# A change to a kernel

A Trainium2 kernel in Tile for eight cores. Each change is traced through the code before it is run; then its result is given, and at the end why.

## The inputs

From the reference program:

~~~python
kernel_name = 'mk_macaron_d1_jaxref_r8_f08bbd'
~~~

The reference program's inputs, by name, type and shape, before any split over the cores:

~~~text
L0_attn_x: bfloat16 [16, 256, 256]
L0_attn_Wq: bfloat16 [2048, 256]
L0_attn_Wk: bfloat16 [512, 256]
L0_attn_Wv: bfloat16 [512, 256]
L0_attn_Wo: bfloat16 [256, 2048]
L0_attn_qn_w: bfloat16 [128]
L0_attn_kn_w: bfloat16 [128]
L0_ffn_gate_w: bfloat16 [256, 768]
L0_ffn_up_w: bfloat16 [256, 768]
L0_ffn_down_w: bfloat16 [768, 256]
L0_ffn_gate_scale: bfloat16 [768]
L0_ffn_up_scale: bfloat16 [768]
L0_ffn_down_scale: bfloat16 [256]
~~~

## The kernel

This version passes the check below. Parts that the changes do not touch are left out, as marked.

~~~python
import numpy as np
import ml_dtypes
import concourse.bass as bass
import concourse.tile as tile
from concourse import mybir
BF = mybir.dt.bfloat16
F32 = mybir.dt.float32
ALU = mybir.AluOpType
ACT = mybir.ActivationFunctionType
PSUM = bass.MemoryType.PSUM
D = 256
T = 256
HD = 128
NH = 16
NKV = 4
I = 768
# ... lines 17 to 21 left out
def _tables():
    inv = 1.0 / 10000.0 ** (np.arange(0, HD, 2, dtype=np.float32) / HD)
    fr = np.arange(T, dtype=np.float32)[:, None] * inv[None, :]
    emb = np.concatenate([fr, fr], axis=-1)
    cs = np.stack([np.cos(emb).T, np.sin(emb).T], axis=1)
    ident = np.eye(HD, dtype=np.float32)
    rot = np.zeros((HD, HD), np.float32)
    for e in range(64):
        rot[e + 64, e] = -1.0
        rot[e, e + 64] = 1.0
    p = np.arange(128)[:, None]
    q = np.arange(64)[None, :]
    m = ((p >= q) & (p <= q + 64)).astype(np.float32)
    m0 = (p <= q).astype(np.float32)
    mask = np.stack([m0, m, m, m], axis=1)
    neg = np.ascontiguousarray((mask.transpose(2, 1, 0) - 1.0) * 1e30)
    b = ml_dtypes.bfloat16
    return (cs.astype(np.float32), np.stack([ident, rot, -rot], axis=1).astype(b), mask.astype(b), neg.astype(b))
def kernel(tc, ins, outs):
    nc = tc.nc
    V, S, G, PE, SP = nc.vector, nc.scalar, nc.gpsimd, nc.tensor, nc.sync
    x, Wq, Wk, Wv, Wo = (ins["L0_attn_" + n] for n in ("x", "Wq", "Wk", "Wv", "Wo"))
    out = outs[0]
    csn, cmn, mkn, ngn = _tables()
    cs_d = nc.inline_tensor(csn, name="cs_tab")
    cm_d = nc.inline_tensor(cmn, name="cm_tab")
    mk_d = nc.inline_tensor(mkn, name="mk_tab")
    ng_d = nc.inline_tensor(ngn, name="ng_tab")
    from contextlib import ExitStack
    es = ExitStack()
    with es:
        cp = es.enter_context(tc.tile_pool(name="const", bufs=1))
        wp = es.enter_context(tc.tile_pool(name="wts", bufs=1))
        tp = es.enter_context(tc.tile_pool(name="tmp", bufs=2))
        pp = es.enter_context(tc.tile_pool(name="ps", bufs=5, space=PSUM))
        ET = mybir.EngineType
        es.enter_context(tc.manual_schedule(engines={ET.PE, ET.Activation, ET.DVE, ET.Pool, ET.SP}))
        def mm_bank(shape, dt=F32):
            return pp.tile(shape, dt, name="mm")
        xt = cp.tile([128, 4, D], BF, name="xt")
        xsrc = x.rearrange("b (t p) d -> b p t d", p=128)
        cm = cp.tile([128, 3, 128], BF, name="cm")
        ident = cm[:, 0, :]
        gu = wp.tile([128, 2, 2, 2, 384], BF, name="gu", tag="rx2")
        gsrc = ins["L0_ffn_gate_w"].rearrange("(k p) (f i) -> f p k i", p=128, f=2)
        usrc = ins["L0_ffn_up_w"].rearrange("(k p) (f i) -> f p k i", p=128, f=2)
        dw = wp.tile([128, NIT, D], BF, name="dw")
        wqn = wp.tile([128, 24, D], BF, name="wqn", tag="rx0")
        won = wp.tile([128, 2, NH * HD], BF, name="won", tag="rx1")
        wqs = Wq.rearrange("(t p) d -> p t d", p=128)
        SP.dma_start(out=xt[:, 0:2], in_=xsrc[0])
        S.dma_start(out=cm[:], in_=cm_d[:])
        SP.dma_start(out=gu[:, 0, 0], in_=gsrc[0])
        S.dma_start(out=gu[:, 0, 1], in_=usrc[0])
        SP.dma_start(out=xt[:, 2:4], in_=xsrc[1])
        S.dma_start(out=gu[:, 1, 0], in_=gsrc[1])
        SP.dma_start(out=gu[:, 1, 1], in_=usrc[1])
        S.dma_start(out=wqn[:, 16:20], in_=Wk.rearrange("(t p) d -> p t d", p=128))
        SP.dma_start(out=dw[:], in_=ins["L0_ffn_down_w"].rearrange("(t p) d -> p t d", p=128))
        S.dma_start(out=wqn[:, 20:24], in_=Wv.rearrange("(t p) d -> p t d", p=128))
        for i in range(4):
            (SP if i % 2 else S).dma_start(out=wqn[:, 4 * i:4 * i + 4], in_=wqs[:, 4 * i:4 * i + 4])
        for t in range(2):
            SP.dma_start(out=won[:, t], in_=Wo.rearrange("(t p) d -> t p d", p=128)[t])
        sml = cp.tile([128, 14], BF, name="sml")
        with nc.allow_non_contiguous_dma(reason="small"):
            G.dma_start(out=sml[:, 0:6], in_=ins["L0_ffn_gate_scale"].rearrange("(t p) -> p t", p=128))
            G.dma_start(out=sml[:, 6:12], in_=ins["L0_ffn_up_scale"].rearrange("(t p) -> p t", p=128))
            G.dma_start(out=sml[:, 12:13], in_=ins["L0_attn_qn_w"].rearrange("(p o) -> p o", o=1))
            G.dma_start(out=sml[:, 13:14], in_=ins["L0_attn_kn_w"].rearrange("(p o) -> p o", o=1))
        mhalf = cp.tile([128, 4], F32, name="mhalf")
        G.memset(mhalf[:], -0.5)
        eps_rms = cp.tile([128, 1], F32, name="eps_rms")
        V.memset(eps_rms[:], RMS_EPS)
        ones = cp.tile([128, 32], BF, name="ones")
        V.memset(ones[:], 1.0)
        def copy(eng, dst, src):
            if eng is S:
                S.copy(dst, src)
            else:
                eng.tensor_copy(out=dst, in_=src)
        class LN:
# ... lines 104 to 112 stand in the diff
                V.bn_aggr(out=self.mv[:, j], in_=st[:])
            def rstd(self):
                V.tensor_scalar(out=self.ve[:], in0=self.mv[:, :, 1], scalar1=LN_EPS, scalar2=None, op0=ALU.add)
                G.tensor_tensor(out=self.rs[:], in0=self.ve[:], in1=mhalf[:, 0:len(self.tts)], op=ALU.pow)
            def norm(self, again=False):
                if not again:
                    self.xn = [tp.tile([128, D], BF, name="xn", bufs=6) for _ in self.tts]
# ... lines 120 to 135 stand in the diff
        def quant_gu(f):
            src = gu[:, f].rearrange("p i k c -> p (i k c)")
            dst = guq[:, f].rearrange("p i k c -> p (i k c)")
            c = quant_c(src, 1536)
            t = tp.tile([128, 1536], BF, name="qt", bufs=2)
            V.tensor_tensor(out=t[:], in0=src, in1=c[:], op=ALU.add)
            G.tensor_tensor(out=dst[:, 768:], in0=t[:, 768:], in1=c[:, 768:], op=ALU.subtract)
            V.tensor_tensor(out=dst[:, 0:768], in0=t[:, 0:768], in1=c[:, 0:768], op=ALU.subtract)
        wqT = wp.tile([128, 2, 24, 128], BF, name="wqT")
        def transpose_w(t4, eng):
            ps = mm_bank([128, 2, 4, 128], BF)
            for k in range(2):
                for i in range(4):
                    PE.transpose(ps[:, k, i], wqn[:, t4 * 4 + i, k * 128:(k + 1) * 128], ident)
            copy(eng, wqT[:, :, t4 * 4:t4 * 4 + 4], ps[:])
        woT = wp.tile([128, NH, D], BF, name="woT")
        def transpose_wo(h4, eng):
            ps = mm_bank([128, 4, 2, 128], BF)
            for hh in range(4):
                for t in range(2):
                    PE.transpose(ps[:, hh, t], won[:, t, (4 * h4 + hh) * 128:(4 * h4 + hh + 1) * 128], ident)
            copy(eng, woT[:, 4 * h4:4 * h4 + 4], ps[:].rearrange("p h t c -> p h (t c)"))
        class FFN:
            def __init__(self, srcT, res, dst):
# ... lines 160 to 173 stand in the diff
            def down_mm(self, j):
                self.po[j] = po = pp.tile([128, D], F32, name="o", bufs=3)
                for it in range(NIT):
                    PE.matmul(po[:], self.fT[:, it, j * 128:(j + 1) * 128], dwq[:, it], start=it == 0, stop=it == NIT - 1)
            def down_add(self, j):
                V.tensor_tensor(out=self.dst[j], in0=self.po[j][:], in1=self.res[:, j], op=ALU.add)
        xnT1 = cp.tile([128, 2, 512], BF, name="xnT1")
        l0 = LN(xt, (0, 1), xnT1, 0)
        l1 = LN(xt, (2, 3), xnT1, 256)
        S.preload_act_table_set("silu_and_others")
        l0.stats(0)
        l0.stats(1)
        l0.rstd()
        quant_gu(0)
        l0.norm()
        l0.transpose(S)
# ... lines 190 to 198 stand in the diff
        dsb = cp.tile([128, D], BF, name="dsb")
        G.dma_start(out=dsb[:], in_=ins["L0_ffn_down_scale"][:].partition_broadcast(128))
        cs = cp.tile([128, 2, T], F32, name="cs")
        G.dma_start(out=cs[:], in_=cs_d[:])
        mask = cp.tile([128, 4, 64], BF, name="mask")
        G.dma_start(out=mask[:], in_=mk_d[:])
        dq0 = wp.tile([128, NIT * D], BF, name="dq0", tag="rx3")
        dsh = cp.tile([128, D], BF, name="dsh")
        dwq = wp.tile([128, NIT, D], BF, name="dwq")
        dwf = dw[:].rearrange("p a d -> p (a d)")
        dc = quant_c(dwf, NIT * D)
        dt = tp.tile([128, NIT * D], BF, name="qt", bufs=2)
        x1 = cp.tile([128, 4, D], F32, name="x1")
        x2 = cp.tile([128, 4, D], F32, name="x2")
        f0 = FFN(xnT1[:, :, 0:256], xt[:, 0:2], [x1[:, j] for j in (0, 1)])
        f1 = FFN(xnT1[:, :, 256:512], xt[:, 2:4], [x1[:, j] for j in (2, 3)])
        transpose_w(4, S)
        for it in range(3):
            f0.gate_up(it)
        G.tensor_tensor(out=dt[:, 768:], in0=dwf[:, 768:], in1=dc[:, 768:], op=ALU.add)
        G.tensor_tensor(out=dq0[:, 768:], in0=dt[:, 768:], in1=dc[:, 768:], op=ALU.subtract)
        V.tensor_tensor(out=dt[:, 0:768], in0=dwf[:, 0:768], in1=dc[:, 0:768], op=ALU.add)
        V.tensor_tensor(out=dq0[:, 0:768], in0=dt[:, 0:768], in1=dc[:, 0:768], op=ALU.subtract)
        l1.transpose(S)
        for it in range(3, 6):
            f0.gate_up(it)
        transpose_w(5, S)
        V.tensor_scalar(out=dsh[:], in0=dsb[:], scalar1=0.5, scalar2=None, op0=ALU.mult)
        V.tensor_tensor(out=dwq[:], in0=dq0[:].rearrange("p (a d) -> p a d", d=D), in1=dsh[:].unsqueeze(1).to_broadcast([128, NIT, D]), op=ALU.mult)
        for it in range(3):
            f1.gate_up(it)
        f0.down(0)
        xTs, khs, vts, cTs = [], [], [], []
        KEY0 = (0, 0, 64, 128)
        VT = (0, 0, 1, 2)
        for b in range(2):
            khs.append(cp.tile([128, 2, 4, T], BF, name="kh%d" % b))
            xTs.append(cp.tile([128, 2, T], BF, name="xT%d" % b))
            vts.append(cp.tile([128, 3, 512], BF, name="vt%d" % b))
            cTs.append(cp.tile([128, NH, T], BF, name="cT%d" % b))
        w1 = cp.tile([128, 2], F32, name="w1")
        V.tensor_scalar(out=w1[:, 0:1], in0=smf[:, 12:13], scalar1=1.0, scalar2=None, op0=ALU.add)
# ... lines 241 to 265 stand in the diff
            G.memset(sel[32 * h:32 * h + 32, h], 1.0 / 32)
        def pe_broadcast(r, n):
            out = []
            for h2 in range(2):
                ps = mm_bank([128, 2, n])
                for hh in range(2):
                    PE.matmul(ps[:, hh], sel[:, 2 * h2 + hh], r[:], start=True, stop=True)
                out.append(ps)
            return out
        esum = cp.tile([128, 8, 2], F32, name="esum")
        rsum = cp.tile([128, 8], F32, name="rsum")
        tiny = cp.tile([128, 1], F32, name="tiny")
        G.memset(tiny[:], 2.0 ** -62)
        flag = cp.tile([1, 1], mybir.dt.int32, name="flag")
        class Bundle:
            def __init__(self, b, g):
                self.b, self.g = b, g
# ... lines 283 to 324 stand in the diff
                    PE.matmul(ps[:, 0], ident, mk[:, 0, g], start=True, stop=False)
# ... lines 326 to 337 stand in the diff
                        j = 2 * j2 + jj
                        for i in range(2):
# ... lines 340 to 375 stand in the diff
            V.scalar_tensor_tensor(out=dst, in0=rsum[:], scalar=2.0 ** 38, in1=esum[:, :, 0], op0=ALU.is_le, op1=ALU.mult)
        def raise_flag(ok):
            ps = pp.tile([32, 8, 8], F32, name="o", bufs=3)
            PE.matmul(ps[:], ones[:], ok, start=True, stop=True)
            cnt = tp.tile([1, 1], F32, name="cnt", bufs=1)
# ... lines 381 to 394 stand in the diff
                        for i in range(2):
                            PE.matmul(ps[:, j], u.m[:, i, h, 64 * j:64 * j + 64], khs[b][:, i, g, KEY0[j]:KEY0[j] + 128], start=i == 0, stop=i == 1)
                    sm = tp.tile([64, 4, 128], F32, name="sm", tag="qt", bufs=2)
                    V.tensor_tensor(out=sm[:], in0=ps[:], in1=neg[:], op=ALU.add)
                    mx = tp.tile([64, 4], F32, name="mx")
                    V.tensor_reduce(out=mx[:], in_=sm[:], axis=mybir.AxisListType.X, op=ALU.max)
                    V.tensor_tensor(out=sm[:], in0=sm[:], in1=mx[:].unsqueeze(2).to_broadcast([64, 4, 128]), op=ALU.subtract)
                    S.activation(out=sm[:], in_=sm[:], func=ACT.Exp)
# ... lines 403 to 409 stand in the diff
                        PE.transpose(pT[:, j], pb[:, j], cm[0:64, 0, 0:64])
                    S.copy(pt[:, :, h], pT[:])
                for j2 in range(2):
                    ps = mm_bank([128, 2, 4, 64])
                    for jj in range(2):
                        j = 2 * j2 + jj
                        PE.matmul(ps[:, jj], vts[b][:, VT[j], g * 128:(g + 1) * 128], pt[:, j], start=True, stop=True)
# ... lines 417 to 483 stand in the diff
        osrc = out.rearrange("(r b) (t p) d -> b t p r d", b=2, p=128)
        every = [wp.tile([128, 8, D + NOK[i]], BF, name="every%d" % i, tag="rx%d" % i) for i in range(4)]
        def gather(cc, i):
            cc.remote_dma_broadcast_einops(every[i][:], xo[i][:], remote_sem=cc.sems[i], repeat="R p f -> S p R f")
        def store(cc, i):
# ... lines 489 to 536 stand in the diff
                g.down(1)
            with collective() as cc:
                for i in range(4):
                    gather(cc, i)
                for i in range(4):
                    store(cc, i)
~~~

## The check

Each version is built for the chip and then run in the instruction-level simulator with its race detector on. The run must end, and the outputs must be finite and agree with the reference within bounds. A version can fail by a data race, a semaphore race, a deadlock, NaN or inf, wrong values, a read of memory that it has not written, or a refusal by the build. The simulator fills memory that was never written with NaN and refuses most reads of bytes that still belong to an earlier tile. Tile gives a tile its slot at its first write; tiles of one tag take their slots in the order in which the code first writes them, while other ready work may be reordered; a deadlock over slots is found when the kernel is built.

## Change 1, to the kernel above

~~~diff
--- before.py
+++ after.py
@@ -104,9 +104,9 @@
             def __init__(self, src, tts, dstT, off):
                 self.src, self.tts, self.dstT, self.off = src, tts, dstT, off
                 n = len(tts)
-                self.mv = tp.tile([128, n, 2], F32, name="mv", bufs=3)
-                self.ve = tp.tile([128, n], F32, name="ve", bufs=3)
-                self.rs = tp.tile([128, n], F32, name="rs", bufs=3)
+                self.mv = tp.tile([128, n, 2], F32, name="mv", bufs=8)
+                self.ve = tp.tile([128, n], F32, name="ve", bufs=8)
+                self.rs = tp.tile([128, n], F32, name="rs", bufs=8)
             def stats(self, j):
                 st = tp.tile([128, 6], F32, name="st", bufs=4)
                 V.bn_stats(out=st[:], in_=self.src[:, self.tts[j]])
@@ -120,16 +120,22 @@
                 for tt, j, xn in zip(self.tts, range(2), self.xn):
                     V.tensor_scalar(out=xn[:], in0=self.src[:, tt], scalar1=self.mv[:, j, 0:1], scalar2=self.rs[:, j:j + 1], op0=ALU.subtract, op1=ALU.mult)
             def transpose(self, eng):
-                ps = mm_bank([128, 2, 2, 128], BF)
-                for j in range(2):
+                self.transpose_mm()
+                self.transpose_copy(eng)
+            def transpose_mm(self):
+                n = len(self.tts)
+                self.ps = ps = mm_bank([128, 2, n, 128], BF)
+                for j in range(n):
                     for k in range(2):
                         PE.transpose(ps[:, k, j], self.xn[j][:, k * 128:(k + 1) * 128], ident)
-                copy(eng, self.dstT[:, :, self.off:self.off + 256].rearrange("p k (j t) -> p k j t", j=2), ps[:])
+            def transpose_copy(self, eng):
+                n = len(self.tts)
+                copy(eng, self.dstT[:, :, self.off:self.off + 128 * n].rearrange("p k (j t) -> p k j t", j=n), self.ps[:])
         U16 = mybir.dt.uint16
         def quant_c(src, n):
-            e = tp.tile([128, n], BF, name="qe", bufs=1)
+            e = tp.tile([128, n], BF, name="qe", tag="m", bufs=3)
             V.tensor_scalar(out=e[:].bitcast(U16), in0=src.bitcast(U16), scalar1=0x7F80, scalar2=None, op0=ALU.bitwise_and)
-            c = tp.tile([128, n], BF, name="qc", bufs=2)
+            c = tp.tile([128, n], BF, name="qc", tag="m", bufs=3)
             V.tensor_scalar(out=c[:], in0=e[:], scalar1=2.0 ** -6, scalar2=24.0, op0=ALU.max, op1=ALU.mult)
             return c
         guq = wp.tile([128, 2, 2, 2, 384], BF, name="guq")
@@ -160,14 +166,15 @@
                 self.srcT, self.res, self.dst = srcT, res, dst
                 self.fT = tp.tile([128, NIT, T], BF, name="fT")
                 self.po = [None, None]
-            def gate_up(self, it):
-                ps = mm_bank([128, 2, T])
+            def gate_up(self, it, j=None):
+                n, lo = (T, 0) if j is None else (128, 128 * j)
+                ps = mm_bank([128, 2, n])
                 for i in range(2):
                     for k in range(2):
-                        PE.matmul(ps[:, i], guq[:, it // 3, i, k, (it % 3) * 128:(it % 3 + 1) * 128], self.srcT[:, k], start=k == 0, stop=k == 1)
-                sg = tp.tile([128, T], BF, name="sg", bufs=3)
+                        PE.matmul(ps[:, i], guq[:, it // 3, i, k, (it % 3) * 128:(it % 3 + 1) * 128], self.srcT[:, k, lo:lo + n], start=k == 0, stop=k == 1)
+                sg = tp.tile([128, n], BF, name="sg%d" % n, bufs=4)
                 S.activation(out=sg[:], in_=ps[:, 0], func=ACT.Silu, scale=gs[:, it:it + 1])
-                V.scalar_tensor_tensor(out=self.fT[:, it], in0=ps[:, 1], scalar=us[:, it:it + 1], in1=sg[:], op0=ALU.mult, op1=ALU.mult)
+                V.scalar_tensor_tensor(out=self.fT[:, it, lo:lo + n], in0=ps[:, 1], scalar=us[:, it:it + 1], in1=sg[:], op0=ALU.mult, op1=ALU.mult)
             def down(self, j):
                 self.down_mm(j)
                 self.down_add(j)
@@ -190,9 +197,9 @@
         l1.stats(0)
         l1.stats(1)
         l1.rstd()
-        quant_gu(1)
         smf = cp.tile([128, 14], F32, name="smf")
         V.tensor_copy(out=smf[:], in_=sml[:])
+        quant_gu(1)
         gs = smf[:, 0:6]
         us = smf[:, 6:12]
         l1.norm()
@@ -241,25 +248,29 @@
         V.tensor_scalar(out=w1[:, 1:2], in0=smf[:, 13:14], scalar1=1.0, scalar2=HD ** -0.5, op0=ALU.add, op1=ALU.mult)
         tabs = cp.tile([128, 2, 2, T], BF, name="tabs")
         l2 = [LN(x1, (2 * b, 2 * b + 1), xTs[b], 0) for b in range(2)]
+        l2[0].stats(0)
         f0.down(1)
-        l2[0].stats(0)
         l2[0].stats(1)
         l2[0].rstd()
         for i in (1, 0):
             G.tensor_scalar(out=tabs[:, i], in0=cs[:], scalar1=w1[:, i:i + 1], scalar2=None, op0=ALU.mult)
         l2[0].norm()
-        for it in range(3, 6):
-            f1.gate_up(it)
+        f1.gate_up(3)
+        f1.gate_up(4)
+        l2[0].transpose_mm()
+        f1.gate_up(5)
         transpose_w(0, S)
-        l2[0].transpose(V)
+        l2[0].transpose_copy(V)
         S.preload_act_table_set("natural_log_exp_and_others")
-        dp = es.enter_context(tc.tile_pool(name="dram", bufs=4, space=bass.MemoryType.DRAM))
-        def row_broadcast(dst, r, n):
+        dp = es.enter_context(tc.tile_pool(name="dram", bufs=12, space=bass.MemoryType.DRAM))
+        def to_dram(r, n):
             d = dp.tile([4, n], BF, name="rd")
             SP.dma_start(out=d[:], in_=r[0:128:32])
+            return d
+        def from_dram(dst, d):
             SP.dma_start(out=dst, in_=d[:].rearrange("h t -> (h t)").partition_broadcast(128))
-        FAST_B = (0, 1, 2, 3, 8, 9)
-        FAST_E = (8, 9)
+        FAST_B = ()
+        FAST_E = ()
         sel = cp.tile([128, 4, 128], BF, name="sel")
         G.memset(sel[:], 0.0)
         for h in range(4):
@@ -283,42 +294,48 @@
                 self.i = 5 * b + (0 if g is None else g + 1)
                 self.wcols = 16 if g is None else 4 * g
                 self.tab = 1 if g is None else 0
-            def A(self):
+                self.fast_b = self.i in FAST_B
+            def A(self, engs=(S, S)):
                 xT = xTs[self.b]
-                self.qb = qb = tp.tile([128, 4, T], BF, name="qb", bufs=5)
-                self.sq = sq = tp.tile([128, 4, T], BF, name="sq", bufs=3)
+                self.qb = qb = tp.tile([128, 4, T], BF, name="qb", bufs=6)
                 for h2 in range(2):
                     ps = mm_bank([128, 2, T])
                     for hh in range(2):
                         for k in range(2):
                             PE.matmul(ps[:, hh], wqT[:, k, self.wcols + 2 * h2 + hh], xT[:, k, 0:T], start=k == 0, stop=k == 1)
-                    S.copy(qb[:, 2 * h2:2 * h2 + 2], ps[:])
-                    (V if self.i in FAST_B else G).tensor_tensor(out=sq[:, 2 * h2:2 * h2 + 2], in0=qb[:, 2 * h2:2 * h2 + 2], in1=qb[:, 2 * h2:2 * h2 + 2], op=ALU.mult)
+                    copy(engs[h2], qb[:, 2 * h2:2 * h2 + 2], ps[:])
+            def square(self, engs=(V, V)):
+                self.sq = sq = tp.tile([128, 4, T], BF, name="sq", bufs=4)
+                for h2 in range(2):
+                    h = slice(2 * h2, 2 * h2 + 2)
+                    engs[h2].tensor_tensor(out=sq[:, h], in0=self.qb[:, h], in1=self.qb[:, h], op=ALU.mult)
             def B(self):
                 ss = pp.tile([128, T], F32, name="o", bufs=3)
                 for h in range(4):
                     PE.matmul(ss[32 * h:32 * h + 32], ones[:], self.sq[:, h], start=True, stop=True, tile_position=(0, 32 * h))
-                ln = tp.tile([128, T], F32, name="ln", bufs=3)
-                r = tp.tile([128, T], BF, name="r", bufs=4)
+                ln = tp.tile([128, T], F32, name="ln", bufs=2)
+                self.r = r = tp.tile([128, T], BF, name="r", bufs=8)
                 S.activation(out=ln[:], in_=ss[:], func=ACT.Ln, scale=1.0 / HD, bias=eps_rms[:])
                 S.activation(out=r[:], in_=ln[:], func=ACT.Exp, scale=-0.5)
-                self.rb = rb = tp.tile([128, 4, T], BF, name="rb", bufs=4)
-                self.r = r
-                if self.i not in FAST_B:
-                    row_broadcast(rb[:].rearrange("p h t -> p (h t)"), r, T)
-            def R(self):
-                self.rb = pe_broadcast(self.r, T)
+                if not self.fast_b:
+                    self.rd = to_dram(r, T)
+            def H(self):
+                if self.fast_b:
+                    self.rb = pe_broadcast(self.r, T)
+                else:
+                    self.rb = tp.tile([128, 4, T], BF, name="rb", bufs=5)
+                    from_dram(self.rb[:].rearrange("p h t -> p (h t)"), self.rd)
             def C(self):
                 qb = self.qb
-                if self.i in FAST_B:
+                if self.fast_b:
                     for h2 in range(2):
                         V.tensor_tensor(out=qb[:, 2 * h2:2 * h2 + 2], in0=qb[:, 2 * h2:2 * h2 + 2], in1=self.rb[h2][:], op=ALU.mult)
                 else:
                     V.tensor_tensor(out=qb[:], in0=qb[:], in1=self.rb[:], op=ALU.mult)
-                self.m = m = tp.tile([128, 2, 4, T], BF, name="m", bufs=3)
+                self.m = m = tp.tile([128, 2, 4, T], BF, name="m", tag="m", bufs=3)
                 V.tensor_tensor(out=m[:], in0=qb[:].unsqueeze(1).to_broadcast([128, 2, 4, T]),
                                 in1=tabs[:, self.tab].unsqueeze(2).to_broadcast([128, 2, 4, T]), op=ALU.mult)
-            def KH(self):
+            def K(self, engs):
                 kh, mk = khs[self.b], self.m
                 for g in range(4):
                     ps = mm_bank([128, 2, T])
@@ -326,12 +343,10 @@
                     PE.matmul(ps[:, 0], cm[:, 1], mk[:, 1, g], start=False, stop=True)
                     PE.matmul(ps[:, 1], ident, mk[:, 1, g], start=True, stop=False)
                     PE.matmul(ps[:, 1], cm[:, 2], mk[:, 0, g], start=False, stop=True)
-                    copy(S, kh[:, :, g], ps[:])
+                    copy(engs[g], kh[:, :, g], ps[:])
             def D(self):
-                if self.g is None:
-                    return self.KH()
                 g, mq, kh = self.g, self.m, khs[self.b]
-                self.pt = pt = tp.tile([128, 4, 4, 64], BF, name="pt", bufs=4)
+                self.pt = pt = tp.tile([128, 4, 4, 64], BF, name="pt", bufs=6)
                 for j2 in range(2):
                     ps = mm_bank([128, 2, 4, 64])
                     for jj in range(2):
@@ -340,36 +355,36 @@
                             PE.matmul(ps[:, jj], kh[:, i, g, KEY0[j]:KEY0[j] + 128], mq[:, i, :, 64 * j:64 * j + 64], start=i == 0, stop=i == 1)
                     S.activation(out=pt[:, 2 * j2:2 * j2 + 2], in_=ps[:], func=ACT.Exp,
                                  accum_out=esum[:, 4 * self.b + g, j2:j2 + 1])
-                    (V if j2 and self.i < 7 else G).tensor_tensor(out=pt[:, 2 * j2:2 * j2 + 2], in0=pt[:, 2 * j2:2 * j2 + 2],
-                                    in1=mask[:, 2 * j2:2 * j2 + 2].unsqueeze(2).to_broadcast([128, 2, 4, 64]), op=ALU.mult)
+            def M(self, engs):
+                for j2 in range(2):
+                    p = self.pt[:, 2 * j2:2 * j2 + 2]
+                    engs[j2].tensor_tensor(out=p, in0=p, in1=mask[:, 2 * j2:2 * j2 + 2].unsqueeze(2).to_broadcast([128, 2, 4, 64]), op=ALU.mult)
             def E(self):
-                if self.g is None:
-                    return
                 pl = pp.tile([128, 256], F32, name="o", bufs=3)
                 for j in range(4):
                     PE.matmul(pl[32 * j:32 * j + 32], ones[:], self.pt[:, j].rearrange("p h q -> p (h q)"), start=True, stop=True, tile_position=(0, 32 * j))
-                ll = tp.tile([128, 256], F32, name="ln", bufs=3)
+                ll = tp.tile([128, 256], F32, name="ln", bufs=2)
                 S.activation(out=ll[:], in_=pl[:], func=ACT.Ln, bias=tiny[:])
-                rl = tp.tile([128, 256], BF, name="r", bufs=4)
+                self.rl = rl = tp.tile([128, 256], BF, name="r", bufs=8)
                 k = 4 * self.b + self.g
                 S.activation(out=rl[:], in_=ll[:], func=ACT.Exp, scale=-1.0, accum_out=rsum[:, k:k + 1])
-                self.rlb = rlb = tp.tile([128, 4, 256], BF, name="rlb", bufs=3)
+                if self.i not in FAST_E:
+                    self.rld = to_dram(rl, 256)
+            def G(self):
+                self.rlb = rlb = tp.tile([128, 4, 256], BF, name="rlb", bufs=5)
                 if self.i in FAST_E:
-                    for j2, ps in enumerate(pe_broadcast(rl, 256)):
+                    for j2, ps in enumerate(pe_broadcast(self.rl, 256)):
                         copy(S, rlb[:, 2 * j2:2 * j2 + 2], ps[:])
                 else:
-                    row_broadcast(rlb[:].rearrange("p h t -> p (h t)"), rl, 256)
-            def F(self):
-                if self.g is None:
-                    return
+                    from_dram(rlb[:].rearrange("p h t -> p (h t)"), self.rld)
+            def F(self, j2):
                 g = self.g
-                for j2 in range(2):
-                    ps = mm_bank([128, 2, 4, 64])
-                    for jj in range(2):
-                        j = 2 * j2 + jj
-                        PE.matmul(ps[:, jj], vts[self.b][:, VT[j], g * 128:(g + 1) * 128], self.pt[:, j], start=True, stop=True)
-                    V.tensor_tensor(out=cTs[self.b][:, 4 * g:4 * g + 4, 128 * j2:128 * j2 + 128].rearrange("p h (j q) -> p j h q", j=2),
-                                    in0=ps[:], in1=self.rlb[:, 2 * j2:2 * j2 + 2].rearrange("p j (h q) -> p j h q", h=4), op=ALU.mult)
+                ps = mm_bank([128, 2, 4, 64])
+                for jj in range(2):
+                    j = 2 * j2 + jj
+                    PE.matmul(ps[:, jj], vts[self.b][:, VT[j], g * 128:(g + 1) * 128], self.pt[:, j], start=True, stop=True)
+                V.tensor_tensor(out=cTs[self.b][:, 4 * g:4 * g + 4, 128 * j2:128 * j2 + 128].rearrange("p h (j q) -> p j h q", j=2),
+                                in0=ps[:], in1=self.rlb[:, 2 * j2:2 * j2 + 2].rearrange("p j (h q) -> p j h q", h=4), op=ALU.mult)
         def check_sums(dst):
             V.tensor_scalar(out=esum[:], in0=esum[:], scalar1=2.0 ** 60, scalar2=None, op0=ALU.is_le)
             V.tensor_tensor(out=esum[:, :, 0], in0=esum[:, :, 0], in1=esum[:, :, 1], op=ALU.mult)
@@ -381,14 +396,14 @@
             V.tensor_reduce(out=cnt[:], in_=ps[0:1].rearrange("p a b -> p (a b)"), axis=mybir.AxisListType.X, op=ALU.min)
             V.tensor_scalar(out=flag[:], in0=cnt[:], scalar1=127.5, scalar2=None, op0=ALU.is_lt)
         def robust_attention(b):
-            neg = tp.tile([64, 4, 128], BF, name="neg", tag="qe", bufs=1)
+            neg = tp.tile([64, 4, 128], BF, name="neg", bufs=1)
             SP.dma_start(out=neg[:], in_=ng_d[:])
             for g in range(4):
                 u = Bundle(b, g)
-                u.i = FAST_B[0]
-                for st in "ABRC":
+                u.fast_b = True
+                for st in "A square B H C".split():
                     getattr(u, st)()
-                pt = tp.tile([128, 4, 4, 64], BF, name="pt", bufs=4)
+                pt = tp.tile([128, 4, 4, 64], BF, name="pt", bufs=6)
                 for h in range(4):
                     ps = mm_bank([64, 4, 128])
                     for j in range(4):
@@ -403,7 +418,7 @@
                     sl = tp.tile([64, 4], F32, name="sl")
                     V.tensor_reduce(out=sl[:], in_=sm[:], axis=mybir.AxisListType.X, op=ALU.add)
                     V.reciprocal(out=sl[:], in_=sl[:])
-                    pb = tp.tile([64, 4, 128], BF, name="pb", tag="qc", bufs=2)
+                    pb = tp.tile([64, 4, 128], BF, name="pb", tag="rb", bufs=5)
                     V.tensor_tensor(out=pb[:], in0=sm[:], in1=sl[:].unsqueeze(2).to_broadcast([64, 4, 128]), op=ALU.mult)
                     pT = mm_bank([128, 4, 64], BF)
                     for j in range(4):
@@ -417,67 +432,30 @@
                     S.copy(cTs[b][:, 4 * g:4 * g + 4, 128 * j2:128 * j2 + 128].rearrange("p h (j q) -> p j h q", j=2), ps[:])
             for j in range(2):
                 wo(b, j)
-        def values(b):
+        def values(b, engs):
             for j in range(3):
                 ps = mm_bank([128, 512])
                 for k in range(2):
                     PE.matmul(ps[:], xTs[b][:, k, 64 * j:64 * j + 128], wqT[:, k, 20:24].rearrange("p a c -> p (a c)"), start=k == 0, stop=k == 1)
-                copy(V if j % 2 else S, vts[b][:, j], ps[:])
+                copy(engs[j], vts[b][:, j], ps[:])
+        wops = {}
+        def wo_mm(b, j, g):
+            tt = 2 * b + j
+            if g == 0:
+                wops[tt] = pp.tile([128, D], F32, name="o", bufs=3)
+            for h in range(4 * g, 4 * g + 4):
+                PE.matmul(wops[tt][:], cTs[b][:, h, j * 128:(j + 1) * 128], woT[:, h], start=h == 0, stop=h == NH - 1)
+        def wo_add(b, j):
+            tt = 2 * b + j
+            V.tensor_tensor(out=x2[:, tt], in0=wops[tt][:], in1=x1[:, tt], op=ALU.add)
         def wo(b, j):
-            tt = 2 * b + j
-            po = pp.tile([128, D], F32, name="o", bufs=3)
-            for h in range(NH):
-                PE.matmul(po[:], cTs[b][:, h, j * 128:(j + 1) * 128], woT[:, h], start=h == 0, stop=h == NH - 1)
-            V.tensor_tensor(out=x2[:, tt], in0=po[:], in1=x1[:, tt], op=ALU.add)
+            for g in range(4):
+                wo_mm(b, j, g)
+            wo_add(b, j)
         us_ = [Bundle(b, g) for b in range(2) for g in (None, 0, 1, 2, 3)]
-        def do(stage, i):
-            if 0 <= i < 10:
-                getattr(us_[i], stage)()
         xnT3 = [cp.tile([128, 2, T], BF, name="xnT3%d" % b) for b in range(2)]
-        l3 = [LN(x2, (2 * b, 2 * b + 1), xnT3[b], 0) for b in range(2)]
-        def f1_down():
-            for j in range(2):
-                f1.down_add(j)
-                l2[1].stats(j)
-            l2[1].rstd()
-        def wo0(j):
-            wo(0, j)
-            l3[0].stats(j)
-            if j:
-                l3[0].rstd()
-        extra = {
-            "fm": lambda: (f1.down_mm(0), f1.down_mm(1)),
-            "fd": f1_down,
-            "l2n": l2[1].norm,
-            "l2t": lambda: l2[1].transpose(S),
-            "v0": lambda: values(0),
-            "v1": lambda: values(1),
-            "w1": lambda: transpose_w(1, V),
-            "w2": lambda: transpose_w(2, V),
-            "w3": lambda: transpose_w(3, V),
-            "o0": lambda: (transpose_wo(0, V), transpose_wo(1, S)),
-            "o1": lambda: (transpose_wo(2, V), transpose_wo(3, V)),
-            "wo0": lambda: wo0(0),
-            "wo1": lambda: wo0(1),
-            "l3n": l3[0].norm,
-            "l3t": lambda: l3[0].transpose(V),
-        }
-        order = """
-            A0 A1 B0 fm R0 C0 B1 R1 w1 C1 fd v0 l2n A2 D0 B2 l2t w2 R2 A3 C2 D1 B3 w3 R3
-            A4 E1 o0 C3 D2 B4
-            A5 o1 E2 D3 B5
-            A6 F1 C4 E3 B6 D4 v1
-            A7 F2 C5 E4 D5 B7
-            A8 F3 C6 B8 D6
-            A9 R8 F4 C7 E6 D7 B9 C8 wo0 R9
-            D8 E7 wo1 C9 F6 D9 E8 l3n F7 E9 l3t
-        """
-        for tok in order.split():
-            if tok in extra:
-                extra[tok]()
-            else:
-                do(tok[0], int(tok[1:]))
-        NOK = (0, 8, 0, 0)
+        l3 = [LN(x2, (tt,), xnT3[tt // 2], tt % 2 * 128) for tt in range(4)]
+        NOK = (0, 0, 8, 0)
         xo = [cp.tile([128, D + NOK[i]], BF, name="xo%d" % i) for i in range(4)]
         g0 = FFN(xnT3[0], x2[:, 0:2], [xo[j][:, 0:D] for j in (0, 1)])
         g1 = FFN(xnT3[1], x2[:, 2:4], [xo[j][:, 0:D] for j in (2, 3)])
@@ -489,48 +467,95 @@
             cc.wait_inc(cc.sems[i], 16, acquire=[every[i][:]])
             SP.dma_start(out=osrc[i // 2, i % 2], in_=every[i][:, :, 0:D])
         collective = lambda: tc.collective(replica_groups=[list(range(8))], shared_outs=[e[:] for e in every], sems=4)
+        def token(k, n, o):
+            if k == "A":
+                us_[n].A(o)
+            elif k == "S":
+                us_[n].square(o)
+            elif k == "K":
+                us_[5 * n].K(o)
+            elif k == "V":
+                values(n, o)
+            elif k == "M":
+                us_[n].M(o)
+            elif k in "BHCDEG":
+                getattr(us_[n], k)()
+            elif k in "Ff":
+                us_[n].F("Ff".index(k))
+            elif k == "w":
+                transpose_w(n, o[0])
+            elif k == "o":
+                transpose_wo(n, o[0])
+            elif k == "x":
+                f1.down_mm(n)
+            elif k == "y":
+                f1.down_add(n)
+                l2[1].stats(n)
+                if n:
+                    l2[1].rstd()
+            elif k == "l":
+                l2[1].norm()
+            elif k == "t":
+                l2[1].transpose(o[0])
+            elif k == "W":
+                tt, g = n // 4, n % 4
+                wo_mm(tt // 2, tt % 2, g)
+                if g == 3:
+                    wo_add(tt // 2, tt % 2)
+                    l3[tt].stats(0)
+                    l3[tt].rstd()
+            elif k == "N":
+                l3[n].norm()
+            elif k == "T":
+                l3[n].transpose(o[0])
+            elif k == "Z":
+                S.preload_act_table_set("silu_and_others")
+            elif k == "q":
+                g0.gate_up(n)
+            elif k == "g":
+                g1.gate_up(n % 6, n // 6)
+        order = """
+            w1:S A0:VS x0 S0:VV A1:SS y0 B0 x1 H0 S1:VV w3:S y1 A2:VS B1 H1 S2:VG A4:VS w2:S S4:VG l o0:V o2:V B2
+            t:V C0 A3:SS H2 S3:GV B4 A5:SS H4 S5:GG A6:VS B3 C1 K0:SSSV B5 D1 H3 S6:GG H5 C2 A7:VS M1:GV B6 S7:GG
+            C4 H6 A8:SV E1 D2 o1:V B7 M2:GV A9:VS D4 V0:SSS G1 C3 H7 S8:GG D3 B8 S9:GG C5 E2 H8 C6 M3:GG K1:VSVS
+            M4:GG B9 C7 G2 D6 H9 E3 o3:V f1 E4 C8 G3 D7 M6:GG G4 V1:SSS F1 f2 M7:GG C9 E6 D8 G6 F2 f3 f4 E7 W4 W5
+            D9 M8:GG F4 F3 W6 M9:GV E8 G7 W7 F6 E9 f6 W0 N1 W1 W2 G8 W3 f7 F7 N0 Z W12 f8 T1:S W8 F8 G9 W13 F9
+            T0:S W9 f9 q4 W10 W11 W14 W15 q0 q1 q3 q2 q5 N2 N3 d0 T2:S T3:V d1 g11 g6 g3 g4 g0 g2 g1 g5 g8 g7 g10
+            g9 d2 d3
+        """
+        toks = [(t[0], t[1:].split(":")) for t in order.split()]
+        toks = [(k, int(a[0] or 0), [{"S": S, "V": V, "G": G}[e] for e in (a[1] if len(a) > 1 else "")]) for k, a in toks]
+        first = [k for k, _, _ in toks].index("d")
+        for t in toks[:first]:
+            token(*t)
         with collective() as cc:
-            S.preload_act_table_set("silu_and_others")
-            check_sums(xo[1][:, D:D + 8])
-            us_[8].F()
-            us_[9].F()
-            g0.gate_up(0)
-            wo(1, 0)
-            g0.gate_up(1)
-            l3[1].stats(0)
-            wo(1, 1)
-            l3[1].stats(1)
-            l3[1].rstd()
-            for it in range(2, 6):
-                g0.gate_up(it)
-            l3[1].norm()
-            g0.down(0)
-            l3[1].transpose(V)
-            g0.down(1)
-            gather(cc, 0)
-            gather(cc, 1)
-            store(cc, 0)
-            store(cc, 1)
-            for it in range(6):
-                g1.gate_up(it)
-            for j in range(2):
-                g1.down(j)
-                gather(cc, 2 + j)
-            store(cc, 2)
-            raise_flag(every[1][:, :, D:D + 8])
-            store(cc, 3)
+            last = None
+            for k, n, o in toks[first:]:
+                if k != "d":
+                    token(k, n, o)
+                    continue
+                if n == 2:
+                    check_sums(xo[2][:, D:D + 8])
+                (g0 if n < 2 else g1).down(n % 2)
+                gather(cc, n)
+                if last is not None:
+                    store(cc, last)
+                last = n
+            raise_flag(every[2][:, :, D:D + 8])
+            store(cc, last)
         bad = nc.values_load(flag[0:1, 0:1], min_val=0, max_val=1)
         with tc.If(bad > 0, preferred_fallthrough_block=False):
             S.preload_act_table_set("natural_log_exp_and_others")
             for b in range(2):
                 robust_attention(b)
-                for j in range(2):
-                    l3[b].stats(j)
-                l3[b].rstd()
-                l3[b].norm(True)
+                for ln in l3[2 * b:2 * b + 2]:
+                    ln.stats(0)
+                    ln.rstd()
+                    ln.norm(True)
             S.preload_act_table_set("silu_and_others")
             for b, g in enumerate((g0, g1)):
-                l3[b].transpose(V)
+                for ln in l3[2 * b:2 * b + 2]:
+                    ln.transpose(V)
                 for it in range(6):
                     g.gate_up(it)
                 g.down(0)
~~~

### Trace

1. The hunks, in order.
 - LN: mv, ve and rs go to bufs 8; transpose is split into `transpose_mm` and `transpose_copy`, for n tiles.
 - quant_c: qe and qc share tag "m", bufs 3.
 - gate_up: an optional column half `lo`; sg is named by width, bufs 4.
 - smf moves before `quant_gu(1)`; `l2[0].stats(0)` moves before `f0.down(1)`; the l2[0] transpose is split round `gate_up(5)`.
 - DRAM rows: `to_dram`/`from_dram`, bufs 12; FAST_B and FAST_E are empty.
 - Bundle: stages A, square, B, H, C, K, D, M, E, G, F; bufs of qb 6, sq 4, ln 2, r 8, rb 5, pt 6, rlb 5.
 - Robust path: neg gets its own slot, pb takes tag "rb".
 - wo is split by head group over "o" banks; l3 becomes four one-tile LNs; NOK moves its 8 columns to index 2.
 - A token list replaces the old order; the d tokens run inside the collective.

2. LN with n=1. ps is [128,2,1,128]. The destination is `self.off:self.off + 128 * n` with off 0 or 128, rearranged with j=1. `zip(self.tts, range(2), self.xn)` stops after one tile. Eight LNs exist (l0, l1, two l2, four l3), so bufs 8 gives each its own mv/ve/rs, kept for the If branch. xn has 6 slots; the l3 objects own the last four, so `norm(True)` finds them live.

3. Can tag "m" block? First writes before the branch: e0, c0, e1, c1, e2, dc, then m of C0, C1, C2, C4, C3, C5 to C9. e is dead once c is computed. c1 can take e0's slot, free. e2 can take e1's slot, free, or c0's, whose readers are `quant_gu(0)`, earlier on V and G. dc's readers precede C0.
 - Middle: at C4, C0 (K0) and C1 (D1) are done; live are 2 and 4. At C3, D2 and D4 stand earlier.
 - C5, C6, then K1 before C7; D6 before C8, D7 before C9.
 At most three are live, and each release stands earlier in the text.

4. Other slots, in text order.
 - qb: A0 A1 A2 A4 A3 A5, then A6 after C0, A7 after C1, A8 after C2, A9 after C4. At A9 the live set is 3,5,6,7,8,9: six.
 - pt: D1 D2 D4 D3 D6 D7; D8 is the seventh and F1/f1 precede it; D9 follows F2/f2.
 - rb: at H5 live 2,4,3,5, four.
 - rlb: G1 to G4 live, F1 frees 1 before G6; four at G6.
 - sq: at most two are open together.
 - rd: these tiles lie in DRAM, outside the SBUF and PSUM slots.
 SP is in order, and each `from_dram` waits on its row's `to_dram` and on earlier readers. No cycle follows.

5. PSUM: "mm" 5 plus "o" 3 make eight banks. x0, y0, B0, x1, y1, B1 leave at most two open. W4 opens an o bank to W7, with E8 inside. W0 to W3 follow E9. W12 and W8 are open together until W11 and W15; no E or B lies inside. l2[0].ps is held across one gate_up and one transpose_w: three banks.
 Each group has its own bank and sends `start=h == 0` once, so interleaving W12 with W8 clears no foreign bits; the Trainium skill (PSUM) limits the clearing to the bank written.

6. Does each token find its data?
 - wqT: A1 needs w0 (before), A2 w1, A3 w2, A4 w3, all earlier. A5 on b=1 follows l and t.
 - K0 follows C0 and precedes D1; K1 follows C5 and precedes D6. V0 precedes f1, V1 precedes f6.
 - M1 before E1, M2 before E2, M3 and M4 before E3 and E4, M7 before E7, M9 before E9.
 - E before G before F: E1 G1 f1; E9 G9 F9.
 - W4..W7 (columns 128 to 255) need f1..f4, present; W0..W3 need F1..F4; W12..W15 need f6..f9; W8..W11 need F6..F9. All stand earlier, f9 and F9 included.
 - N1 after W7, N0 after W3; q4 after T1 and T0; N2, N3 after W11, W15; g tokens after T2, T3. All twelve g and six q occur; d2 follows g0..g5 and g6..g11.

7. Engines. A, K, V, T, w and o use S or V only, so GpSimd never gets PSUM. G appears only in squares and masks over SBUF. Method `G` in the class does not hide the engine: method bodies take the outer `G`, and the defaults name only S and V. Z precedes no later Exp or Ln until the branch preloads again. "t:V" parses to n=0.

8. Collective end. d0 gathers 0; d1 gathers 1, stores 0; d2 runs check_sums into `xo[2][:, D:D + 8]`, then gathers 2 and stores 1; d3 gathers 3, stores 2 with `wait_inc(... acquire=...)`; then raise_flag reads every[2], already acquired; store 3 ends. The width 264 fits both xo[2] and every2, and slot rx2 (6144 bytes) holds 4224. esum and rsum are complete after E9. The index moved everywhere it is named.

9. Robust branch. `u.fast_b = True` makes B skip to_dram and H broadcast through two banks. pb is 1024 bytes in a 2048-byte rb slot. neg's own 1024 bytes do not share. `wo` calls g 0 to 3, then the add.

10. Space, in bytes per partition. wts: gu 6144, dw 3072, wqn 12288, won 8192, guq 6144, wqT 12288, woT 8192, rx3 4096, dwq 3072 = 63488.
 const: xt 2048, cm 768, xnT1 2048, dsb, mask and dsh 1536, cs 2048, x1 and x2 8192, kh 8192, xT 2048, vt 6144, cT 16384, tabs 2048, sel 1024, xnT3 2048, xo 2064 or a little more, small ones near 416 = about 57010.
 tmp: qt 6144, xn 3072, sg 3072, fT 6144, qb 12288, sq 8192, ln 2048, r 4096, rb 10240, m 12288, pt 12288, rlb 10240, neg 1024, small ones near 1060 = about 92200.
 Total about 212700 against about 208 KiB (SBUF page of the Trainium skill). It fits narrowly; the rounding of small tiles and tiles in omitted lines are not decidable here.

11. Moved smf: V waits on the sml DMAs, issued earlier on the GpSimd queue; those DMAs do not wait on V. `stats(0)` reads x1[:,0], written by `f0.down(0)`.

12. Weighing: no ordering, slot or index fault was found. The riskiest access is the interleaved W accumulation, closed by separate "o" banks and one start each. The remaining doubt is the narrow space margin. The forecast is a pass.

Verdict before the run: it passes the check (chance of passing: 80 in 100).

### Result

The version passed the check.

## Why change 1 passed

A near version deadlocked:

~~~text
concourse.bass_interp.DeadlockException: Deadlock detected!
Tile mv_435 (needed by I-1342, InstBNStatsAggregate from kernel.py::113) is waiting for a slot of tag 'mv' (without tag= or offset=, a tile's tag is its name) of pool 'tmp' (bufs=3); all of that tag's slots are held by mv_426, mv_429, mv_432.
Tile sg256_1382 (needed by I-1383, InstActivation from kernel.py::176) is waiting for a slot of tag 'sg256' (without tag= or offset=, a tile's tag is its name) of pool 'tmp' (bufs=4); all of that tag's slots are held by sg256_1350, sg256_1358, sg256_1366, sg256_1374.
If the tiles on a line above must be live at the same time, raise bufs= for their tag or give some of them another tag.
[cut]
~~~

From that version to this one:

~~~diff
--- before.py
+++ after.py
@@ -105,7 +105,7 @@
                 self.src, self.tts, self.dstT, self.off = src, tts, dstT, off
                 n = len(tts)
-                self.mv = tp.tile([128, n, 2], F32, name="mv", bufs=3)
-                self.ve = tp.tile([128, n], F32, name="ve", bufs=3)
-                self.rs = tp.tile([128, n], F32, name="rs", bufs=3)
+                self.mv = tp.tile([128, n, 2], F32, name="mv", bufs=8)
+                self.ve = tp.tile([128, n], F32, name="ve", bufs=8)
+                self.rs = tp.tile([128, n], F32, name="rs", bufs=8)
             def stats(self, j):
                 st = tp.tile([128, 6], F32, name="st", bufs=4)
~~~

The place that could most easily have broken is the LN statistics. The change turns `l3` into four one-tile LNs, and the `tc.If` branch calls `ln.stats(0)`, `ln.rstd()` and `ln.norm(True)` on all four. Each `self.mv` is therefore accessed again at the end of the kernel, and no `l3` slot is released before that. Four mv tiles must be live together.

The line that keeps this right is `name="mv", bufs=8`, with the same for `ve` and `rs`: eight LN objects exist, so nobody waits.

The near version had `bufs=3`. Its message says mv_435 waits while mv_426, mv_429 and mv_432 hold every slot. Ids three apart fit one mv, ve, rs triple per object, so these are likely `l3[3]` and `l3[0]` to `l3[2]`. In the token list W7, W3, W11 and W15 finish in that order, so `l3[3]` is the fourth to write. The second line of the message is likely a consequence: the aggregate blocks VectorE, so four sg256 tiles (likely q0, q1, q3, q2) are never consumed and q5 waits.

The starting kernel had only two `l3` LNs held for the branch, which fits three slots. The rule, that a slot stays held until its tile's last access, comes from the message together with the code. The deadlock gives no program, so nothing reaches a chip.

The trace in hindsight. Step 2 decided it: "bufs 8 gives each its own mv/ve/rs, kept for the If branch" names both the slots and the late reader, though step 12 ranks the interleaved W accumulation as the riskier access. The recounts hold: six live qb at A9, four rlb at G6, at most three of tag m, and 63488, about 57010 and about 92200 bytes. Step 10 leaves its small tiles in doubt, and the pass settles that doubt: the kernel fits. The pass also settles the slot and PSUM orders of steps 3 to 5 for the build and simulator.

To carry over. When one object is split into several that a late conditional branch touches again, count how many of their tiles stay live until that branch and compare the count with `bufs` of each tag.
